# A change to a kernel

A Trainium2 kernel in raw Bass. Each change is traced through the code before it is run; then its result is given, and at the end why.

## The inputs

From the reference program:

~~~python
kernel_name = 'mk_conv_preact_d2_conv_nchw32_f63137'
_drawn_inputs = setup_inputs
def setup_inputs(seed: int = 0):
    np.random.seed(seed)
    _w = jnp.asarray
    def _rec_inputs():
        import jax
        import jax.numpy as jnp
        _gk = jax.random.key(seed)
        x = 7.22e-05 + 1 * jax.random.normal(jax.random.fold_in(_gk, 1), (4, 32, 256, 256), jnp.float32)
        return x
    x = _rec_inputs()
    def _L0_conv_setup():
        import jax, jax.numpy as jnp
        import numpy as np
        PI = np.pi
        EPS_A = 0.0001
        def _frft_1d(x, a):
            a = jnp.clip(a, EPS_A, 2.0 - EPS_A)
            N = x.shape[-1]
            x = jnp.fft.ifftshift(x, axes=-1)
            alpha = a * PI / 2.0
            tan_a2 = jnp.tan(a * PI / 4.0)
            sin_a = jnp.sin(alpha)
            n = jnp.arange(N, dtype=jnp.float32) - N // 2
            c1 = jnp.exp(-1j * PI * n ** 2 * tan_a2 / N)
            c2 = jnp.exp(-1j * PI * n ** 2 / (N * sin_a))
            y = jnp.fft.ifft(jnp.fft.fft(x * c1, axis=-1) * c2, axis=-1)
            y = y * c1 / jnp.sqrt(jnp.abs(sin_a) + 1e-12)
            return jnp.fft.fftshift(y, axes=-1)
        def _frft2d(x, ax, ay):
            y = _frft_1d(x, ay)
            y = jnp.swapaxes(_frft_1d(jnp.swapaxes(y, -1, -2), ax), -1, -2)
            return y
        key = jax.random.key(seed)
        kx, = jax.random.split(key, 1)
        B, C, H, W = (4, 32, 256, 256)
        x = jax.random.normal(kx, (B, C, H, W), dtype=jnp.float32)
        alpha = jnp.float32(0.5)
        w = jnp.zeros((C, 2 * C), dtype=jnp.float32)
        w = w.at[jnp.arange(C), jnp.arange(C)].set(1.0)
        return {'x': x, 'alpha': alpha, 'w': w}
    _L0_conv_all = _L0_conv_setup()
    _L0_conv_in = {k: v for k, v in _L0_conv_all.items() if k in ('alpha', 'w', )}
    del _L0_conv_all
    def _L1_conv_setup():
        import jax, jax.numpy as jnp
        import numpy as np
        key = jax.random.key(seed)
        k1, k2 = jax.random.split(key)
        x = jax.random.normal(k1, (8, 32, 252, 252), dtype=jnp.float32)
        weight = jax.random.normal(k2, (32, 32, 5, 5), dtype=jnp.float32)
        return {'x': x, 'weight': weight}
    _L1_conv_all = _L1_conv_setup()
    _L1_conv_in = {k: v for k, v in _L1_conv_all.items() if k in ('weight', )}
    del _L1_conv_all
    return {
        "x": x,
        "L0_conv_alpha": _L0_conv_in["alpha"],
        "L0_conv_w": _L0_conv_in["w"],
        "L1_conv_weight": _L1_conv_in["weight"],
    }
def setup_inputs(seed=0):
    import zlib
    import numpy as np
    out = dict(_drawn_inputs(seed))
    spreads = {}
    factors = {}
    for name, (base, spread) in spreads.items():
        noise = np.random.default_rng([zlib.crc32(name.encode()), seed]).standard_normal(out[name].shape)
        drawn = base * np.exp(spread * noise) if base else spread * noise
        out[name] = jnp.asarray(drawn.astype(out[name].dtype))
    for name, factor in factors.items():
        out[name] = (out[name] * factor).astype(out[name].dtype)
    return out
~~~

## The kernel

This version passes the check below. Parts that the changes do not touch are left out, as marked.

~~~python
from contextlib import ExitStack
import numpy as np
import concourse.bass as bass
from concourse import mybir
P = 128
F32 = mybir.dt.float32
F16 = mybir.dt.float16
I32 = mybir.dt.int32
ALU = mybir.AluOpType
ACT = mybir.ActivationFunctionType
AX_X = mybir.AxisListType.X
PI = float(np.float32(np.pi))
PI_LOW = float(np.pi - np.float64(np.float32(np.pi)))
HALF_PI = float(np.float32(np.pi / 2))
HALF_PI_LOW = float(np.pi / 2 - np.float64(np.float32(np.pi / 2)))
TWO_PI_A = 6.28125
TWO_PI_B = float(np.float32(2 * np.pi - TWO_PI_A))
TWO_PI_C = float(np.float32(2 * np.pi - TWO_PI_A - np.float64(np.float32(2 * np.pi - TWO_PI_A))))
ROUND = 12582912.0
X_SCALE = 64.0
G_SCALE = 4096.0
ROW_SCALE = 64.0
W_SCALE = 128.0
EPS = 1e-5
def frft_conv_kernel(nc, x, alpha, grid_sq, dft_cos, dft_sin, mix_w, conv_w, tap, quad_mean, out, pol_dram, x1_dram):
    B, C, H, W = x.shape
    Q = P // C
    NB = H // P
    EW, OW = W // 2 + 1, W // 2 - 1
    NBLK = H // Q
    WP = W + 4
    KT = 5
    CB = 5
    NCH = B * C
    NPAIRS = NCH // 2
    NGROUP = NPAIRS // 2
    NU = H // (2 * Q)
    NCHUNK = H // (4 * Q)
    SLOTS = 6
    RAWS = 6
    WIDE = 36
    LINKS1 = 7
    LINKS2 = 14
    assert P == Q * C and NB == 2 and C == 32 and NU == 32 and NCHUNK == 16
    MIX = C + 6
    STAT2 = MIX + NU // 2
    CONV = STAT2 + 6
    FIRST, LAST = -10, CONV + 2 * B * NCHUNK + 1
    with ExitStack() as ctx:
        def sb(name, shape, dt=F32):
            return ctx.enter_context(nc.sbuf_tensor(name, shape, dt))
        psum = ctx.enter_context(nc.psum_tensor("psum", [P, 8, 512], F32))
        arena = sb("arena", [P, SLOTS * 6 * W])
        polin = arena[:, 0:SLOTS * 4 * W].rearrange("p (s j t w) -> p s j t w", s=SLOTS, j=2, t=2)
        res = arena[:, SLOTS * 4 * W:SLOTS * 6 * W].rearrange("p (s j w) -> p s j w", s=SLOTS, j=2)
        dft = arena[:, 0:1024].rearrange("p (s k m) -> p s k m", s=2, k=2)
        kern = arena[:, 1024:3072].rearrange("p (s k n) -> p s k n", s=2, k=2)
# ... lines 58 to 64 left out
        Z = sb("Z", [P, 2, 2, 2, 2, H], F16)
# ... lines 66 to 70 left out
        mid = sb("mid", [1, 2, 3, EW], F16)
# ... lines 72 to 76 left out
        mixw = sb("mixw", [P, 2, P])
# ... lines 78 to 86 left out
        ang_s = sb("ang_s", [P, 3, 3])
        sc = sb("sc", [P, 16])
        bst1 = sb("bst1", [P, 8, 6])
        mv1 = sb("mv1", [P, 2, 2])
        gw1 = sb("gw1", [P, 4, 2])
        gn1 = sb("gn1", [P, 2, 4])
        bst2 = sb("bst2", [P, NU, 6])
        gn2 = sb("gn2", [P, 2, 16])
        wmax = sb("wmax", [P, 3])
        names = """consts_in dft_in mats_in w_in setup_p setup_v setup_a setup_mm g_ready parts_done gcol_hi gcol_lo gcol_ready gfull_hi gfull_lo gfull_ready sum_ready mid_in link
            st1_bn st1_v st1_p st1_read st1_a link1 norm_done fold_done raw_hi raw_lo
            s1_mm z_hi z_lo zmid_in0 zmid_in1 s2_mm odd_done y_free sq_done sum_done r_done d_done p_done rec_done q_done u_done sgn_done ang_done
            pol_out0 pol_out1 pol_out2 pol_out3 mix_mm x1_done st2_done
            gn2_v gn2_p gn2_read gn2_a gn2_done link2 w_ready
            xc_in0 xc_in1 xc_n xc_pad xc_extra xc_dif xc_hi xc_lo cv_mm cv_part cv_free cv_out0 cv_out1""".split()
        names += [f"{n}{i}" for n in ("pol_in", "res_in", "x1_out") for i in range(SLOTS)] + [f"raw_in{i}" for i in range(RAWS)]
        S = {n: ctx.enter_context(nc.semaphore(n)) for n in names}
        def wait(eng, name, n):
            if n > 0:
                eng.wait_ge(S[name], n)
        def channel(m):
            return 0 <= m < NCH
        def wide(m):
            return m < WIDE
        def row_halves(m):
            return raw[:, m // 2 % RAWS, m % 2].rearrange("p k (f w) -> p f k w", f=2)
        def group_at(n, first):
            s, r = divmod(n - first, 4)
            return s if r == 0 and 0 <= s < NGROUP else None
        def units_at(n):
            b, r = divmod(n - MIX, C)
            return [NU * b + 2 * r + e for e in range(2)] if 0 <= b < B and r < NU // 2 else []
        def chunk_at(n, ago):
            k, r = divmod(n - CONV + ago, 2)
            return k if r == 0 and 0 <= k < B * NCHUNK else None
        def stat2_at(n, first):
            b, r = divmod(n - STAT2 - first, C)
            return b if r == 0 and 0 <= b < B else None
        def copies(u):
            return {0: ((0, 0, 1, 0),), 1: ((3, NBLK, 0, 0),), NU - 2: ((2, NBLK, 1, 3),), NU - 1: ((1, NBLK, 0, 3),)}.get(u, ())
        def stored(unit):
            mine = range(unit % SLOTS, unit + 1, SLOTS)
            return 16 * sum(2 + len(copies(v % NU)) for v in mine)
        def loads(k, slots):
            return 16 * (k // slots + 1)
# ... lines 132 to 139 left out
        GCOL = ((0, 0, EW), (3 * EW, 1, OW))
        def gcol_part(j):
            base, first, n = GCOL[j]
            part = parts[:, j, :].rearrange("p (i n) -> p i n", i=2)[:, :, first:first + n]
            return (part, *(Gcol[:, t, base + n:base + 3 * n].rearrange("p (i n) -> p i n", i=2) for t in range(2)))
        g_rows = [full.rearrange("p (i n) -> p i n", i=2) for full in (g_sum, parts[:, 2, :])]
        def minus_im(j):
            base, _, n = GCOL[j]
            return [Gcol[:, t, base:base + n] for t in range(2)]
        block = ctx.enter_context(nc.Block())
        @block.sync
        def _(sp):
            sp.dma_start(grid[:, 0, :], grid_sq).then_inc(S["consts_in"], 16)
            sp.dma_start(sc[:, 0:1], alpha.to_broadcast([P, 1])).then_inc(S["consts_in"], 16)
            sp.dma_start(dft[:, 0, :, :], dft_cos.rearrange("(k p) m -> p k m", p=P)).then_inc(S["dft_in"], 16)
            sp.dma_start(dft[:, 1, :, :], dft_sin.rearrange("(k p) m -> p k m", p=P)).then_inc(S["dft_in"], 16)
            def load_raw(p):
                if wide(2 * (p - RAWS)):
                    wait(sp, "raw_lo", 2 * (p - RAWS) + 2)
                else:
                    wait(sp, "fold_done", p - RAWS + 1 - WIDE // 2)
                g = p % (C // 2)
                sp.dma_start(raw[:, p % RAWS], x_rows[p // (C // 2), :, 2 * g:2 * g + 2]).then_inc(S[f"raw_in{p % RAWS}"], 16)
            load_raw(0)
            load_raw(1)
            sp.dma_start(convw_raw[:, 0:2], conv_w).then_inc(S["w_in"], 16)
            sp.dma_start(mixw[:, :, :], mix_w).then_inc(S["mats_in"], 16)
            sp.dma_start(tapm[:, :, :], tap).then_inc(S["mats_in"], 16)
            sp.dma_start(quadm[:, :], quad_mean).then_inc(S["mats_in"], 16)
            for p in range(2, RAWS):
                load_raw(p)
# ... lines 171 to 182 left out
            def store_x1(u):
                b, r, s = u // NU, u % NU, u % SLOTS
                sp.wait_ge(S["x1_done"], u + 1)
                for j in range(2):
                    k, q = divmod(2 * r + j + 1, Q)
                    sp.dma_start(x1_blocks[b, :, q, k:k + 3 * (NBLK // Q) + 1:NBLK // Q, :], res[:, s, j, :])\
                        .then_inc(S[f"x1_out{s}"], 16)
                for q, k, j, of in copies(r):
                    sp.dma_start(x1_blocks[b, :, q, k, :], res[of::Q, s, j, :]).then_inc(S[f"x1_out{s}"], 16)
            def store_pol(m):
                sp.wait_ge(S["ang_done"], m + 1)
                sp.dma_start(pol_rows[m], pol[:, m % 4].rearrange("p h t w -> p h (t w)")).then_inc(S[f"pol_out{m % 4}"], 16)
            def load_mid(m):
                sp.wait_ge(S["z_lo"], m + 1)
                wait(sp, "s2_mm", m - 1)
                for gt in range(2):
                    sp.dma_start(Zmid[4 * gt:4 * gt + 4, m % 2, :], Z[0:1, m % 2, 1].rearrange("p t i r -> p (t i r)")).then_inc(S[f"zmid_in{m % 2}"], 16)
            def load_chunk(k):
                cb, e = divmod(k, NCHUNK)
                if e == 0:
                    for s in range(SLOTS):
                        sp.wait_ge(S[f"x1_out{s}"], stored(max(u for u in range((cb + 1) * NU) if u % SLOTS == s)))
                wait(sp, "xc_lo", k - 1)
                sp.dma_start(x1t[:, k % 2, 0:CB, 1:1 + W], x1_dram[cb, :, 4 * e:4 * e + CB, :]).then_inc(S[f"xc_in{k % 2}"], 16)
            def store_out(k):
                cb, e = divmod(k, NCHUNK)
                for h in range(2):
                    sp.wait_ge(S["cv_free"], 2 * k + h + 1)
                    for j in range(2):
                        r = 16 * e + 8 * j + 4 * h
                        sp.dma_start(out[cb, :, r:r + Q, :], outs[:, h, j, :]).then_inc(S[f"cv_out{h}"], 16)
            def load_weights(b):
                sp.wait_ge(S["w_ready"], 2 * b)
                sp.dma_start(convw_raw[:, 0:2], conv_w).then_inc(S["w_in"], 16)
            def load_gmid(r):
                gt, zt, ri = r // 4, r // 2 % 2, r % 2
                sp.dma_start(Gmid[r:r + 1, 0:EW], mid[0:1, gt, 2 * ri, :]).then_inc(S["mid_in"], 16)
                sp.dma_start(Gmid[r:r + 1, EW:2 * EW], mid[0:1, gt, 1 - ri, :]).then_inc(S["mid_in"], 16)
            for n in range(FIRST, LAST + 2):
                if 8 <= n < 16:
                    sp.wait_ge(S["g_ready"], 2)
                    sp.wait_ge(S["setup_p"], 1)
                    load_gmid(n - 8)
                if units_at(n - 1):
                    store_x1(units_at(n - 1)[1])
                if chunk_at(n, 4) is not None:
                    load_chunk(chunk_at(n, 4))
                for u in units_at(n + 2):
                    load_unit(u)
                if channel(n) and not wide(n):
# ... lines 233 to 246 left out
        def _(pool):
            G = nc.gpsimd
            G.memset(Zmid[:, :, :], 0.0)
            G.memset(Gmid[:, :], 0.0).then_inc(S["setup_p"], 1)
            def full_table_lo():
                pool.wait_ge(S["gfull_hi"], 1)
                for k, rows in enumerate(g_rows):
                    ins = G.tensor_tensor(Gfull[:, 1, k, 1:3, :], rows, Gfull[:, 0, k, 1:3, :], ALU.subtract)
                ins.then_inc(S["gfull_lo"], 1)
            def folded_table_lo():
                pool.wait_ge(S["gcol_hi"], 1)
                for j in range(2):
                    part, hi, lo = gcol_part(j)
                    ins = G.tensor_tensor(lo, part, hi, ALU.subtract)
                ins.then_inc(S["gcol_lo"], 1)
            def channel_lo(m):
                p, c = divmod(m, 2)
                pool.wait_ge(S["raw_hi"], m + 1)
                if wide(m):
                    G.tensor_tensor(split[:, p % 2, 1, :, c], row_halves(m), split[:, p % 2, 0, :, c], ALU.subtract)\
                        .then_inc(S["raw_lo"], 1)
                    return
                f = fold[:, p % 2, :, c].rearrange("p f k w -> p f (k w)")
                hi, lo = (split[:, p % 2, t, :, c].rearrange("p f k w -> p f (k w)") for t in range(2))
                G.tensor_tensor(lo, f, hi, ALU.subtract).then_inc(S["raw_lo"], 1)
            def normalise_pair(p):
                pool.wait_ge(S["link1"], (p // 2 + 1) * LINKS1)
                a = raw[:, p % RAWS].rearrange("p c k w -> p (c k w)")
                G.tensor_scalar(a, a, gn1[:, 0, p % 4:p % 4 + 1], gn1[:, 1, p % 4:p % 4 + 1], ALU.mult, ALU.add)\
                    .then_inc(S["norm_done"], 1)
            def chunk_differences(k):
                buf = x1t[:, k % 2]
                pool.wait_ge(S["xc_pad"], k + 1)
                G.tensor_tensor(buf[:, 5, :], buf[:, 2, :], buf[:, 3, :], ALU.subtract).then_inc(S["xc_extra"], 1)
                G.tensor_tensor(buf[:, 0, :], buf[:, 0, :], buf[:, 1, :], ALU.subtract)
                pool.wait_ge(S["xc_extra"], k + 1)
                G.tensor_tensor(buf[:, 2:5:2, :], buf[:, 2:5:2, :], buf[:, 1:4:2, :], ALU.subtract).then_inc(S["xc_dif"], 1)
            def chunk_lo(k):
                pool.wait_ge(S["xc_hi"], k + 1)
                G.tensor_tensor(conv_in[:, k % 2, 1], x1t[:, k % 2], conv_in[:, k % 2, 0], ALU.subtract).then_inc(S["xc_lo"], 1)
            def sum_of_squares(m):
                pool.wait_ge(S["sq_done"], m + 1)
                G.tensor_tensor(sq[:, m % 2, 0], sq[:, m % 2, 0], sq[:, m % 2, 1], ALU.add).then_inc(S["sum_done"], 1)
            def quotient(m):
                d = sq[:, m % 2, 0]
                pool.wait_ge(S["rec_done"], m + 1)
                G.tensor_tensor(sq[:, m % 2, 1], rec[:, m % 2:m % 2 + 1, :].to_broadcast([P, 2, W]), d[:, ::-1, :], ALU.mult)\
                    .then_inc(S["q_done"], 1)
                pool.wait_ge(S["q_done"], m + 1)
                G.tensor_tensor(pol[:, m % 4, :, 1, :], trf[:, m % 4, :, 0, :], sq[:, m % 2, 1], ALU.mult).then_inc(S["u_done"], 1)
            def denominator(m):
                pool.wait_ge(S["r_done"], m + 1)
                G.tensor_tensor(sq[:, m % 2, 0], sq[:, m % 2, 1], pol[:, m % 4, :, 0, :], ALU.add).then_inc(S["d_done"], 1)
                pool.wait_ge(S["d_done"], m + 1)
                G.tensor_tensor(rec[:, m % 2], sq[:, m % 2, 0, 0], sq[:, m % 2, 0, 1], ALU.mult).then_inc(S["p_done"], 1)
# ... lines 302 to 321 left out
        def _(act):
            A = nc.scalar
            def root_of_variance1(s):
                act.wait_ge(S["st1_v"], 3 * s + 3)
                A.activation(gw1[:, 1, :], gw1[:, 0, :], ACT.Sqrt).then_inc(S["st1_a"], 1)
            act.wait_ge(S["setup_v"], 1)
            A.activation(grid[:, 0, :], grid[:, 1, :], ACT.Sin).then_inc(S["setup_a"], 1)
            act.wait_ge(S["setup_v"], 2)
            A.activation(grid[:, 1, :], grid[:, 1, :], ACT.Sin).then_inc(S["setup_a"], 1)
            root_of_variance1(0)
            def full_table_hi():
                act.wait_ge(S["sum_ready"], 1)
                for k, rows in enumerate(g_rows):
                    ins = A.copy(Gfull[:, 0, k, 1:3, :], rows)
                ins.then_inc(S["gfull_hi"], 1)
            def full_table_minus():
                act.wait_ge(S["gfull_lo"], 1)
                for t in range(2):
                    ins = A.activation(Gfull[:, t, :, 0, :], Gfull[:, t, :, 2, :], ACT.Copy, scale=-1.0)
                ins.then_inc(S["gfull_ready"], 1)
            def folded_table_hi():
                for j in range(2):
                    part, hi, lo = gcol_part(j)
                    ins = A.copy(hi, part)
                ins.then_inc(S["gcol_hi"], 1)
            def folded_table_minus():
                act.wait_ge(S["gcol_lo"], 1)
                for j in range(2):
                    _, hi, lo = gcol_part(j)
                    for im, to in zip((hi[:, 1, :], lo[:, 1, :]), minus_im(j)):
                        ins = A.activation(to, im, ACT.Copy, scale=-1.0)
                ins.then_inc(S["gcol_ready"], 1)
            def root_of_variance2(b):
                g = gn2[:, b % 2]
                act.wait_ge(S["gn2_v"], 4 * b + 3)
                A.activation(g[:, 5:6], g[:, 4:5], ACT.Sqrt).then_inc(S["gn2_a"], 1)
# ... lines 358 to 367 left out
            def rows_hi(m):
                act.wait_ge(S["s1_mm"], m + 1)
                wait(act, "s2_mm", m - 1)
                A.copy(Z[:, m % 2, :, 0].rearrange("p f i r -> p f (i r)"), psum[:, 0:2, :])\
                    .then_inc(S["z_hi"], 1)
            def odd_part(m):
                act.wait_ge(S["s2_mm"], m + 1)
                wait(act, "ang_done", m - 3)
                A.copy(odd[:, m % 2], psum[:, 2:4, 2 * EW:512])
                A.copy(trf[:, m % 4, :, :, 0:EW:EW - 1], psum[:, 2:4, 0:2 * EW]
                       .rearrange("p j (i w) -> p j i w", i=2)[:, :, :, 0:EW:EW - 1]).then_inc(S["odd_done"], 1)
            def squares(m):
                act.wait_ge(S["y_free"], m + 1)
                wait(act, "u_done", m - 1)
                for i in range(2):
                    ins = A.activation(sq[:, m % 2, i], trf[:, m % 4, :, i, :], ACT.Square)
                ins.then_inc(S["sq_done"], 1)
            def root(m):
                act.wait_ge(S["sum_done"], m + 1)
                wait(act, f"pol_out{m % 4}", 16 * (m // 4))
                A.activation(pol[:, m % 4, :, 0, :], sq[:, m % 2, 0], ACT.Sqrt, bias=tiny[:, 0:1])
                A.activation(sq[:, m % 2, 1], trf[:, m % 4, :, 1, :], ACT.Abs).then_inc(S["r_done"], 1)
            def angle(m):
                act.wait_ge(S["u_done"], m + 1)
                A.activation(pol[:, m % 4, :, 1, :], pol[:, m % 4, :, 1, :], ACT.Arctan)
                A.activation(trf[:, m % 4, :, 1, :], trf[:, m % 4, :, 1, :], ACT.Sign).then_inc(S["sgn_done"], 1)
            def normalise_x1(k):
                b = k // NCHUNK
                act.wait_ge(S[f"xc_in{k % 2}"], loads(k, 2))
                act.wait_ge(S["gn2_done"], b + 1)
                A.activation(x1t[:, k % 2, 0:CB, 1:1 + W], x1t[:, k % 2, 0:CB, 1:1 + W], ACT.Identity,
                             bias=gn2[:, b % 2, 12:13], scale=gn2[:, b % 2, 11:12]).then_inc(S["xc_n"], 1)
            def chunk_hi(k):
                act.wait_ge(S["xc_dif"], k + 1)
                wait(act, "cv_mm", 3 * k - 3)
                A.copy(conv_in[:, k % 2, 0], x1t[:, k % 2]).then_inc(S["xc_hi"], 1)
            def rows_out(k, h):
                b = k // NCHUNK
                act.wait_ge(S["cv_mm"], 3 * k + 2 * h + 1)
                wait(act, f"cv_out{h}", 32 * k)
                A.activation(outs[:, h], psum[:, 5 + 2 * h, :].rearrange("p (j w) -> p j w", j=2), ACT.Identity,
                             bias=gn2[:, b % 2, 8:9], scale=gn2[:, b % 2, 9:10]).then_inc(S["cv_part"], 1)
# ... lines 410 to 442 left out
        def _(dve):
            V = nc.vector
            chain = [0]
            def link(ins):
                chain[0] += 1
                ins.then_inc(S["link"], 1)
                dve.wait_ge(S["link"], chain[0])
            def link1(ins, s, n):
                ins.then_inc(S["link1"], 1)
                dve.wait_ge(S["link1"], s * LINKS1 + n)
            def channel_stats(m):
                p, c = divmod(m, 2)
                dve.wait_ge(S[f"raw_in{p % RAWS}"], loads(p, RAWS))
                V.bn_stats(bst1[:, m % 8, :], raw[:, p % RAWS, c].rearrange("p k w -> p (k w)")).then_inc(S["st1_bn"], 1)
            mean, var, root1, work1 = gw1[:, 2, :], gw1[:, 0, :], gw1[:, 1, :], gw1[:, 3, :]
            def spread1(s):
                dve.wait_ge(S["st1_bn"], 4 * s + 4)
                for g in range(2):
                    k = 4 * (s % 2) + 2 * g
                    ins = V.bn_aggr(mv1[:, g, :], bst1[:, k:k + 2, :].rearrange("p c s -> p (c s)"))
                ins.then_inc(S["st1_v"], 1)
            def mean1(s):
                dve.wait_ge(S["st1_p"], 2 * s + 1)
                V.tensor_copy(mean, sums1[:, 0:4:2])
                V.tensor_copy(var, sums1[:, 1:4:2]).then_inc(S["st1_read"], 1)
                dve.wait_ge(S["st1_read"], s + 1)
                link1(V.tensor_tensor(work1, mv1[:, :, 0], mean, ALU.subtract), s, 1)
                V.tensor_tensor(work1, work1, work1, ALU.mult).then_inc(S["st1_v"], 1)
            def var1(s):
                dve.wait_ge(S["st1_p"], 2 * s + 2)
                ins = V.scalar_tensor_tensor(var, sums1_sq, EPS, var, ALU.add, ALU.add)
                ins.then_inc(S["st1_v"], 1)
            def scale1(s):
                k = 2 * (s % 2)
                dve.wait_ge(S["st1_a"], s + 1)
                link1(V.reciprocal(work1, root1), s, 2)
                link1(V.tensor_tensor(work1, work1, var, ALU.mult), s, 3)
                link1(V.tensor_tensor(work1, work1, root1, ALU.add), s, 4)
                link1(V.tensor_scalar(work1, work1, 0.5, None, ALU.mult), s, 5)
                link1(V.reciprocal(gn1[:, 0, k:k + 2], work1), s, 6)
                V.scalar_tensor_tensor(gn1[:, 1, k:k + 2], mean, -1.0, gn1[:, 0, k:k + 2], ALU.mult, ALU.mult)\
                    .then_inc(S["link1"], 1)
            V.memset(ones[:, :], 1.0 / P)
            V.memset(tiny[:, :], 2.0 ** -60)
            dve.wait_ge(S["consts_in"], 16 * 2)
            a = sc[:, 1:2]
            link(V.tensor_scalar(a, sc[:, 0:1], float(np.float32(1e-4)), float(np.float32(2.0 - 1e-4)), ALU.max, ALU.min))
# ... lines 490 to 520 left out
            for part in (TWO_PI_A, TWO_PI_B, TWO_PI_C):
                link(V.scalar_tensor_tensor(th, kk, -part, th, ALU.mult, ALU.add))
            V.tensor_scalar(kk, th, 3.1415925, -3.1415925, ALU.min, ALU.max).then_inc(S["setup_v"], 1)
            dve.wait_ge(S["setup_a"], 1)
            dve.wait_ge(S["setup_v"], 1)
            link(V.scalar_tensor_tensor(kk, kk, -1.0, kk, ALU.mult, ALU.max))
            V.tensor_scalar(kk, kk, -1.0, HALF_PI, ALU.mult, ALU.add).then_inc(S["setup_v"], 1)
            dve.wait_ge(S["setup_a"], 2)
            sin_, cos_ = th, kk
            link(V.tensor_scalar(sc[:, 10:12], sin_[:, 2:4], -1.0, None, ALU.mult))
            dve.wait_ge(S["dft_in"], 32)
            for t in range(2):
                for k in range(2):
                    V.tensor_scalar(kern[:, t, k, 0:256], dft[:, t, k, :], cos_[:, 2 + k:3 + k], None, ALU.mult)
                    ins = V.tensor_scalar(kern[:, t, k, 256:512], dft[:, t, k, :], sc[:, 10 + k:11 + k], None, ALU.mult)
            ins.then_inc(S["g_ready"], 1)
            link(V.tensor_scalar(sc[:, 12:14], cos_[:, 0:2], G_SCALE / W, None, ALU.mult))
            V.tensor_scalar(sc[:, 14:16], sin_[:, 0:2], G_SCALE / W, None, ALU.mult).then_inc(S["setup_v"], 1)
            for m in range(4):
                channel_stats(m)
            spread1(0)
            dve.wait_ge(S["setup_v"], 3)
            dve.wait_ge(S["mats_in"], 48)
            V.tensor_scalar(mixw[:, 0, :], mixw[:, 0, :], sc[:, 9:10], 1.0 / (ROW_SCALE * G_SCALE), ALU.mult, ALU.mult)
            link(V.tensor_scalar(mixw[:, 1, :], mixw[:, 1, :], -2.0 / float(np.pi), None, ALU.mult))
            dve.wait_ge(S["setup_mm"], 1)
            rc, rs = cos_[:, 4:260], sin_[:, 4:260]
            work = [[part_tmp[:, 4 * j + n, :] for n in range(4)] + [parts[:, j, 0:256], parts[:, j, 256:512]]
                    for j in range(3)]
            for j, (t0, t1, ur, ui, gr, gi) in enumerate(work):
                V.tensor_scalar(t0, psum[:, j, 0:256], sc[:, 12 + j // 2:13 + j // 2], None, ALU.mult)
                ins = V.tensor_scalar(t1, psum[:, j, 0:256], sc[:, 14 + j // 2:15 + j // 2], None, ALU.mult)
            link(ins)
            mean1(0)
            for j, (t0, t1, ur, ui, gr, gi) in enumerate(work):
                V.scalar_tensor_tensor(ur, psum[:, j, 256:512], sc[:, 14 + j // 2:15 + j // 2], t0, ALU.mult, ALU.add)
                ins = V.scalar_tensor_tensor(ui, psum[:, j, 256:512], sc[:, 12 + j // 2:13 + j // 2], t1,
                                             ALU.mult, ALU.subtract)
            link(ins)
            var1(0)
            for t0, t1, ur, ui, gr, gi in work:
                V.tensor_tensor(gr, ur, rc, ALU.mult)
                V.tensor_tensor(t1, ui, rs, ALU.mult)
                V.tensor_tensor(gi, ui, rc, ALU.mult)
                ins = V.tensor_tensor(t0, ur, rs, ALU.mult)
            link(ins)
            scale1(0)
            for t0, t1, ur, ui, gr, gi in work:
                V.tensor_tensor(gr, gr, t1, ALU.add)
                ins = V.tensor_tensor(gi, gi, t0, ALU.subtract)
            ins.then_inc(S["parts_done"], 1)
            dve.wait_ge(S["parts_done"], 1)
            link(V.tensor_tensor(g_sum, parts[:, 0, :], parts[:, 1, :], ALU.add))
            rows = g_rows
            for j in range(2):
                ins = V.tensor_scalar(Grow[:, 0, j], rows[j], ROW_SCALE / G_SCALE, None, ALU.mult)
            ins.then_inc(S["sum_ready"], 1)
            link(V.tensor_copy(mid[0:1, 0, 0:2, :], rows[1][0:1, :, 0:EW]))
            V.tensor_tensor(mid[0:1, 1, 0:2, :], rows[1][0:1, :, 0:EW], mid[0:1, 0, 0:2, :], ALU.subtract)
            for j in range(2):
                ins = V.scalar_tensor_tensor(Grow[:, 1, j], rows[j], ROW_SCALE / G_SCALE, Grow[:, 0, j], ALU.mult, ALU.subtract)
            link(ins)
            V.tensor_scalar(mid[0:1, :, 2, :], mid[0:1, :, 1, :], -1.0, None, ALU.mult).then_inc(S["g_ready"], 1)
            def fold_pair(p):
                k, s = p % 2, p % RAWS
                if not wide(2 * (p - 2)):
                    wait(dve, "raw_lo", 2 * (p - 2) + 2)
                dve.wait_ge(S["norm_done"], p + 1)
                a = raw[:, s].rearrange("p c k w -> p (c k) w")
                e = fold[:, k].rearrange("p f c k w -> p f (c k) w")
                V.tensor_copy(e[:, :, :, 0].rearrange("p f n -> p n f"), a[:, :, 0:P + 1:P])
                V.tensor_tensor(e[:, 0, :, 1:P], a[:, :, 1:P], a[:, :, W - 1:P:-1], ALU.add)
                V.tensor_tensor(e[:, 1, :, 1:P], a[:, :, 1:P], a[:, :, W - 1:P:-1], ALU.subtract).then_inc(S["fold_done"], 1)
            def rows_lo(m):
                dve.wait_ge(S["z_hi"], m + 1)
                V.tensor_tensor(Z[:, m % 2, :, 1].rearrange("p f i r -> p f (i r)"), psum[:, 0:2, :],
                                Z[:, m % 2, :, 0].rearrange("p f i r -> p f (i r)"), ALU.subtract).then_inc(S["z_lo"], 1)
            def full_rows(m):
                dve.wait_ge(S["s2_mm"], m + 1)
                wait(dve, "ang_done", m - 3)
                V.tensor_copy(trf[:, m % 4].rearrange("p j i w -> p j (i w)"), psum[:, 2:4, :]).then_inc(S["y_free"], 1)
            def butterflies(m):
                dve.wait_ge(S["odd_done"], m + 1 - WIDE)
                ev = psum[:, 2:4, 0:2 * EW].rearrange("p j (i w) -> p j i w", i=2)[:, :, :, 1:EW - 1]
                od = odd[:, m % 2].rearrange("p j (i w) -> p j i w", i=2)
                V.tensor_tensor(trf[:, m % 4, :, :, 1:EW - 1], ev, od, ALU.add)
                V.tensor_tensor(trf[:, m % 4, :, :, W - 1:EW - 1:-1], ev, od, ALU.subtract).then_inc(S["y_free"], 1)
            def reciprocal(m):
                dve.wait_ge(S["p_done"], m + 1)
                V.reciprocal(rec[:, m % 2], rec[:, m % 2]).then_inc(S["rec_done"], 1)
            def sum_of_squares(m):
                dve.wait_ge(S["sq_done"], m + 1)
                V.tensor_tensor(sq[:, m % 2, 0], sq[:, m % 2, 0], sq[:, m % 2, 1], ALU.add).then_inc(S["sum_done"], 1)
            def signed_angle(m):
                dve.wait_ge(S["sgn_done"], m + 1)
                V.scalar_tensor_tensor(pol[:, m % 4, :, 1, :], pol[:, m % 4, :, 1, :], float(np.pi / 4), trf[:, m % 4, :, 1, :],
                                       ALU.subtract, ALU.mult).then_inc(S["ang_done"], 1)
            def add_mixed(u):
                s = u % SLOTS
                dve.wait_ge(S["mix_mm"], u + 1)
                dve.wait_ge(S[f"res_in{s}"], loads(u, SLOTS))
                V.tensor_tensor(res[:, s], psum[:, 4, :].rearrange("p (j w) -> p j w", j=2), res[:, s], ALU.add)\
                    .then_inc(S["x1_done"], 1)
                dve.wait_ge(S["x1_done"], u + 1)
                V.bn_stats(bst2[:, u % NU, :], res[:, s].rearrange("p j w -> p (j w)")).then_inc(S["st2_done"], 1)
            def pad_x1(k):
                buf = x1t[:, k % 2]
                dve.wait_ge(S["xc_n"], k + 1)
                V.tensor_copy(buf[:, 0:CB, 0:W + 4:W + 3], buf[:, 0:CB, 2:4])
                V.tensor_copy(buf[:, 0:CB, W + 1:W + 3], buf[:, 0:CB, W - 1:W - 3:-1]).then_inc(S["xc_pad"], 1)
            def add_middle(k):
                b = k // NCHUNK
                dve.wait_ge(S["cv_mm"], 3 * k + 2)
                for h in range(2):
                    dve.wait_ge(S["cv_part"], 2 * k + h + 1)
                    V.scalar_tensor_tensor(outs[:, h], psum[:, 6, :].rearrange("p (j w) -> p j w", j=2), gn2[:, b % 2, 9:10],
                                           outs[:, h], ALU.mult, ALU.add).then_inc(S["cv_free"], 1)
            def link2(ins, b, n):
                ins.then_inc(S["link2"], 1)
                dve.wait_ge(S["link2"], b * LINKS2 + n)
            def spread2(b):
                g = gn2[:, b % 2]
                dve.wait_ge(S["st2_done"], (b + 1) * NU)
                V.bn_aggr(g[:, 0:2], bst2[:, :, :].rearrange("p j s -> p (j s)")).then_inc(S["gn2_v"], 1)
            def mean2(b):
                g = gn2[:, b % 2]
                dve.wait_ge(S["gn2_p"], 3 * b + 1)
                V.tensor_copy(g[:, 2:4], sums2[:, 0:2]).then_inc(S["gn2_read"], 1)
                dve.wait_ge(S["gn2_read"], 2 * b + 1)
                link2(V.tensor_tensor(g[:, 6:7], g[:, 0:1], g[:, 2:3], ALU.subtract), b, 1)
                V.tensor_tensor(g[:, 7:8], g[:, 6:7], g[:, 6:7], ALU.mult).then_inc(S["gn2_v"], 1)
            def var2(b):
                g = gn2[:, b % 2]
                dve.wait_ge(S["gn2_p"], 3 * b + 2)
                ins = V.scalar_tensor_tensor(g[:, 4:5], sums2[:, 2:3], EPS, g[:, 3:4], ALU.add, ALU.add)
                ins.then_inc(S["gn2_v"], 1)
            def scale2(b):
# ... lines 658 to 662 left out
                link2(V.tensor_scalar(g[:, 10:11], g[:, 6:7], 0.5, None, ALU.mult), b, 5)
                V.tensor_tensor(wmax[:, 1:2], wmax[:, 0:1], g[:, 10:11], ALU.add).then_inc(S["gn2_v"], 1)
                link2(V.reciprocal(g[:, 7:8], g[:, 10:11]), b, 6)
                link2(V.tensor_scalar(g[:, 11:12], g[:, 7:8], X_SCALE, None, ALU.mult), b, 7)
                V.scalar_tensor_tensor(g[:, 12:13], g[:, 2:3], -1.0, g[:, 11:12], ALU.mult, ALU.mult).then_inc(S["gn2_done"], 1)
                dve.wait_ge(S["w_in"], 16 * (b + 1))
                V.scalar_tensor_tensor(convw_raw[:, 0:2, 3, :], tapm[:, :, :], g[:, 10:11], convw_raw[:, 0:2, 3, :],
                                       ALU.mult, ALU.add).then_inc(S["link2"], 1)
            def factor2(b):
                g = gn2[:, b % 2]
# ... lines 673 to 681 left out
            def weights(b):
                g, to = gn2[:, b % 2], convw[:, b % 2]
                wait(dve, "cv_mm", 3 * NCHUNK * (b - 1))
                V.tensor_scalar(to[:, 0], convw_raw[:, :, :, :], g[:, 14:15], None, ALU.mult).then_inc(S["w_ready"], 1)
                dve.wait_ge(S["w_ready"], 2 * b + 1)
                V.scalar_tensor_tensor(to[:, 1], convw_raw[:, :, :, :], g[:, 14:15], to[:, 0], ALU.mult, ALU.subtract)\
                    .then_inc(S["w_ready"], 1)
                V.tensor_copy(g[:, 15:16], g[:, 14:15]).then_inc(S["link2"], 1)
            for n in range(FIRST, LAST + 2):
                units = units_at(n)
                if chunk_at(n, 2) is not None:
                    pad_x1(chunk_at(n, 2))
                if group_at(n, -5):
                    mean1(group_at(n, -5))
                if group_at(n, -4):
                    var1(group_at(n, -4))
                if stat2_at(n, 0) is not None:
                    spread2(stat2_at(n, 0))
                if stat2_at(n, 1) is not None:
                    mean2(stat2_at(n, 1))
                if stat2_at(n, 2) is not None:
                    var2(stat2_at(n, 2))
# ... lines 704 to 712 left out
                    rows_lo(n)
                if channel(n - 4):
                    signed_angle(n - 4)
                if units:
                    add_mixed(units[0])
                if chunk_at(n, -2) is not None:
                    add_middle(chunk_at(n, -2))
                if group_at(n, -3):
                    scale1(group_at(n, -3))
                if 4 <= n + 10 < NCH:
                    channel_stats(n + 10)
                if channel(n - 1):
                    (full_rows if wide(n - 1) else butterflies)(n - 1)
                if units:
                    add_mixed(units[1])
                if group_at(n, -7):
                    spread1(group_at(n, -7))
                if n == 2:
                    dve.wait_ge(S["w_in"], 16)
                    V.tensor_reduce(wmax[:, 2:3], convw_raw[:, 0:2], mybir.AxisListType.XYZ, ALU.min)
                    link(V.tensor_reduce(wmax[:, 0:1], convw_raw[:, 0:2], mybir.AxisListType.XYZ, ALU.max))
                    V.scalar_tensor_tensor(wmax[:, 0:1], wmax[:, 2:3], -1.0, wmax[:, 0:1], ALU.mult, ALU.max)
                if stat2_at(n, 4) is not None:
                    factor2(stat2_at(n, 4))
                    weights(stat2_at(n, 4))
        @block.tensor
        def _(pe):
            T = nc.tensor
            pe.wait_ge(S["g_ready"], 1)
            for j, r, tables in ((0, 0, (0,)), (1, 0, (1,)), (2, 1, (0, 1))):
                terms = [(t, k) for t in tables for k in range(2)]
                for t, k in terms:
                    ins = T.matmul(psum[:, j, :], dft[:, t, k, P * r:P * r + P], kern[:, t, k, :],
                                   start=(t, k) == terms[0], stop=(t, k) == terms[-1])
            ins.then_inc(S["setup_mm"], 1)
            mixed = [0]
            sums_read = {}
            def bank_free():
                wait(pe, "x1_done", mixed[0])
                for name, n in sums_read.items():
                    wait(pe, name, n)
            def sum1(s, k):
                pe.wait_ge(S["st1_v"], 3 * s + 1 + k)
                bank_free()
                if k == 0:
                    ins = T.matmul(sums1, ones[:, :], mv1[:, :, :].rearrange("p g s -> p (g s)"), start=True, stop=True)
                else:
                    ins = T.matmul(sums1_sq, ones[:, :], gw1[:, 3, :], start=True, stop=True)
                ins.then_inc(S["st1_p"], 1)
                sums_read["st1_v"] = 3 * s + 2 + k
            def sum2(b, k):
                g = gn2[:, b % 2]
                pe.wait_ge(S["gn2_v"], 4 * b + (1, 2, 4)[k])
                bank_free()
                to, by, of = ((sums2[:, 0:2], quadm, g[:, 0:2]), (sums2[:, 2:3], quadm, g[:, 7:8]),
                              (sums2[:, 3:4], ones, wmax[:, 1:2]))[k]
                T.matmul(to, by[:, :], of, start=True, stop=True).then_inc(S["gn2_p"], 1)
                name, n = (("gn2_v", 4 * b + 2), ("gn2_v", 4 * b + 3), ("gn2_read", 2 * b + 2))[k]
                sums_read[name] = n
            def mix(u):
                s = u % SLOTS
                pe.wait_ge(S[f"pol_in{s}"], loads(u, SLOTS))
                bank_free()
                for t in range(2):
                    ins = T.matmul(psum[:, 4, :], mixw[:, t, :], polin[:, s, :, t, :], start=t == 0, stop=t == 1)
                ins.then_inc(S["mix_mm"], 1)
                mixed[0] += 1
            def first(m):
                k, c = m // 2 % 2, m % 2
                pe.wait_ge(S["raw_lo"], m + 1)
                wait(pe, "z_lo", m)
                for f in range(2):
                    terms = [(kb, xt, gt) for kb in range(NB) for xt, gt in ((0, 0), (0, 1), (1, 0))]
                    for kb, xt, gt in terms:
                        ins = T.matmul(psum[:, f, :], split[:, k, xt, f, c, kb, :], Grow[:, gt, kb].rearrange("p i r -> p (i r)"),
                                       start=(kb, xt, gt) == terms[0], stop=(kb, xt, gt) == terms[-1])
                ins.then_inc(S["s1_mm"], 1)
            def second(m):
                pe.wait_ge(S["z_lo"], m + 1)
                wait(pe, "y_free", m)
                if wide(m):
                    for j in range(2):
                        terms = [(f, ri, zt, gt) for f in range(2) for ri in range(2) for zt, gt in ((0, 0), (0, 1), (1, 0))]
                        for f, ri, zt, gt in terms:
                            ins = T.matmul(psum[:, 2 + j, :], Z[:, m % 2, f, zt, ri, P * j:P * j + P],
                                           Gfull[:, gt, f, 1 - ri:3 - ri, :].rearrange("p i n -> p (i n)"),
                                           start=(f, ri, zt, gt) == terms[0], stop=(f, ri, zt, gt) == terms[-1])
                    ins.then_inc(S["s2_mm"], 1)
                    return
                pe.wait_ge(S[f"zmid_in{m % 2}"], 2 * loads(m - WIDE, 2))
                for j in range(2):
                    for f, base, w, at in ((0, 0, EW, 0), (1, 3 * EW, OW, 2 * EW)):
                        dst = psum[:, 2 + j, at:at + 2 * w]
                        terms = [(ri, zt, gt) for ri in range(2) for zt, gt in ((0, 0), (0, 1), (1, 0))]
                        for ri, zt, gt in terms:
                            c0 = base + (1 - ri) * w
                            ins = T.matmul(dst, Z[:, m % 2, f, zt, ri, P * j:P * j + P], Gcol[:, gt, c0:c0 + 2 * w],
                                           start=(ri, zt, gt) == terms[0], stop=f == 1 and (ri, zt, gt) == terms[-1])
                        if f == 0:
                            ins = T.matmul(dst, Zmid[:, m % 2, P * j:P * j + P], Gmid[:, :], start=False, stop=True)
                ins.then_inc(S["s2_mm"], 1)
            def conv_part(k, j):
                b = k // NCHUNK
                pe.wait_ge(S["w_ready"], 2 * b + 2)
                pe.wait_ge(S["xc_lo"], k + 1)
                passes = [(kx, xt, wt) for kx in range(KT) for xt, wt in ((0, 0), (1, 0), (0, 1))]
                cut = len(passes) // 2
                for n, mine in ((0, passes), (1, passes[:cut])) if j == 0 else ((1, passes[cut:]), (2, passes)):
                    if n == 0:
                        wait(pe, "cv_part", 2 * k - 1)
                    if n == 1 and j == 0:
                        wait(pe, "cv_free", 2 * k)
                    if n == 2:
                        wait(pe, "cv_part", 2 * k)
                    blocks = (slice(0, 6, 5), slice(1, 4, 2), slice(2, 5, 2))[n]
                    for kx, xt, wt in mine:
                        ins = T.matmul(psum[:, 5 + n, :], convw[:, b % 2, wt, (0, 2, 1)[n], kx, :],
                                       conv_in[:, k % 2, xt, blocks, 4 - kx:4 - kx + W],
                                       start=(kx, xt, wt) == passes[0], stop=(kx, xt, wt) == passes[-1])
                    if n != 1 or j == 1:
                        ins.then_inc(S["cv_mm"], 1)
            sum1(0, 0)
            sum1(0, 1)
            pe.wait_ge(S["g_ready"], 2)
            for n in range(FIRST, LAST + 1):
                units = units_at(n)
                if n == 1:
                    pe.wait_ge(S["gfull_ready"], 1)
                if n == WIDE + 1:
                    pe.wait_ge(S["gcol_ready"], 1)
                    pe.wait_ge(S["mid_in"], 16 * 16)
                if channel(n):
                    first(n)
                if units:
                    mix(units[0])
                if channel(n - 1):
                    second(n - 1)
                    if units:
                        mix(units[1])
                for j in range(2):
                    if chunk_at(n, -j) is not None:
                        conv_part(chunk_at(n, -j), j)
                if units and not channel(n - 1):
                    mix(units[1])
                if group_at(n, -6):
                    sum1(group_at(n, -6), 0)
                if group_at(n, -5):
                    sum1(group_at(n, -5), 1)
                for after, k in ((0, 0), (1, 1), (3, 2)):
                    if stat2_at(n, after) is not None:
                        sum2(stat2_at(n, after), k)
def kernel(**inputs):
    import concourse.bacc as bacc
    from concourse.bass_utils import run_bass_kernel_spmd
    f32 = mybir.dt.float32
    x = np.ascontiguousarray(inputs["x"])
    B, C, H, W = x.shape
    Q = P // C
    w0 = np.asarray(inputs["L0_conv_w"])
    w1 = np.asarray(inputs["L1_conv_weight"])
    KT = w1.shape[-1]
# ... lines 874 to 891 left out
    grid_sq = np.concatenate([pos.reshape(2, P).T, frq.reshape(2, P).T, np.tile(pos, (P, 1))], axis=1).astype(np.float32)
# ... lines 893 to 899 left out
    args = [nc.dram_tensor(k, a.shape, f32, kind="ExternalInput").ap() for k, a in arrays.items()]
    args.append(nc.dram_tensor("out", x.shape, f32, kind="ExternalOutput").ap())
    args.append(nc.dram_tensor("pol_dram", (B, C, H, 2, W), f32, kind="Internal").ap())
    args.append(nc.dram_tensor("x1_dram", (B, P, H // Q + 1, W), f32, kind="Internal").ap())
# ... lines 904 to 907 left out
~~~

## The check

Each version is built for the chip and then run in the instruction-level simulator with its race detector on. The run must end, and the outputs must be finite and agree with the reference within bounds. A version can fail by a data race, a semaphore race, a deadlock, NaN or inf, wrong values, a read of memory that it has not written, or a refusal by the build. The simulator fills memory that was never written with NaN and refuses most reads of bytes that still belong to an earlier tile. The race detector takes semaphore waits and drains, with what follows from them, as order. Queue order serves between TensorE's matmuls and transposes, except in the row-tile case below; on another engine it does not order a compute instruction's write after an earlier compute instruction's read, whatever the distance. It also counts as data races, when nothing orders them, two engines on one PSUM bank and 32-partition quadrant, reads included; two matmuls from different row tiles of one tiling mode into one bank and quadrant; and two Pool instructions in which different Q7 cores both read or both write the same 16 partitions, the cores being counted from each operand's start partition. A wait on an engine's compute instruction covers its earlier compute instructions. Most reads of SBUF or PSUM bytes last written under another tensor's name are refused, padding included.

## Change 1, to the kernel above

~~~diff
--- before.py
+++ after.py
@@ -45,6 +45,7 @@
     MIX = C + 6
     STAT2 = MIX + NU // 2
     CONV = STAT2 + 6
+    ALONE = (B - 1) * NU
     FIRST, LAST = -10, CONV + 2 * B * NCHUNK + 1
     with ExitStack() as ctx:
         def sb(name, shape, dt=F32):
@@ -93,7 +94,7 @@
         bst2 = sb("bst2", [P, NU, 6])
         gn2 = sb("gn2", [P, 2, 16])
         wmax = sb("wmax", [P, 3])
-        names = """consts_in dft_in mats_in w_in setup_p setup_v setup_a setup_mm g_ready parts_done gcol_hi gcol_lo gcol_ready gfull_hi gfull_lo gfull_ready sum_ready mid_in link
+        names = """consts_in dft_in mats_in w_in setup_p setup_v setup_a setup_mm g_ready parts_done gcol_hi gcol_lo gcol_ready gfull_hi gfull_lo gfull_ready sum_ready mid_ready mid_in link
             st1_bn st1_v st1_p st1_read st1_a link1 norm_done fold_done raw_hi raw_lo
             s1_mm z_hi z_lo zmid_in0 zmid_in1 s2_mm odd_done y_free sq_done sum_done r_done d_done p_done rec_done q_done u_done sgn_done ang_done
             pol_out0 pol_out1 pol_out2 pol_out3 mix_mm x1_done st2_done
@@ -119,6 +120,8 @@
         def chunk_at(n, ago):
             k, r = divmod(n - CONV + ago, 2)
             return k if r == 0 and 0 <= k < B * NCHUNK else None
+        def mix_bank(u):
+            return 0 if u > ALONE and u % 2 else 4
         def stat2_at(n, first):
             b, r = divmod(n - STAT2 - first, C)
             return b if r == 0 and 0 <= b < B else None
@@ -220,7 +223,7 @@
                 sp.dma_start(Gmid[r:r + 1, EW:2 * EW], mid[0:1, gt, 1 - ri, :]).then_inc(S["mid_in"], 16)
             for n in range(FIRST, LAST + 2):
                 if 8 <= n < 16:
-                    sp.wait_ge(S["g_ready"], 2)
+                    sp.wait_ge(S["mid_ready"], 1)
                     sp.wait_ge(S["setup_p"], 1)
                     load_gmid(n - 8)
                 if units_at(n - 1):
@@ -543,6 +546,8 @@
             dve.wait_ge(S["mats_in"], 48)
             V.tensor_scalar(mixw[:, 0, :], mixw[:, 0, :], sc[:, 9:10], 1.0 / (ROW_SCALE * G_SCALE), ALU.mult, ALU.mult)
             link(V.tensor_scalar(mixw[:, 1, :], mixw[:, 1, :], -2.0 / float(np.pi), None, ALU.mult))
+            for m in range(4, 8):
+                channel_stats(m)
             dve.wait_ge(S["setup_mm"], 1)
             rc, rs = cos_[:, 4:260], sin_[:, 4:260]
             work = [[part_tmp[:, 4 * j + n, :] for n in range(4)] + [parts[:, j, 0:256], parts[:, j, 256:512]]
@@ -558,6 +563,7 @@
                                              ALU.mult, ALU.subtract)
             link(ins)
             var1(0)
+            spread1(1)
             for t0, t1, ur, ui, gr, gi in work:
                 V.tensor_tensor(gr, ur, rc, ALU.mult)
                 V.tensor_tensor(t1, ui, rs, ALU.mult)
@@ -565,6 +571,8 @@
                 ins = V.tensor_tensor(t0, ur, rs, ALU.mult)
             link(ins)
             scale1(0)
+            dve.wait_ge(S["link1"], LINKS1)
+            mean1(1)
             for t0, t1, ur, ui, gr, gi in work:
                 V.tensor_tensor(gr, gr, t1, ALU.add)
                 ins = V.tensor_tensor(gi, gi, t0, ALU.subtract)
@@ -574,13 +582,15 @@
             rows = g_rows
             for j in range(2):
                 ins = V.tensor_scalar(Grow[:, 0, j], rows[j], ROW_SCALE / G_SCALE, None, ALU.mult)
-            ins.then_inc(S["sum_ready"], 1)
-            link(V.tensor_copy(mid[0:1, 0, 0:2, :], rows[1][0:1, :, 0:EW]))
-            V.tensor_tensor(mid[0:1, 1, 0:2, :], rows[1][0:1, :, 0:EW], mid[0:1, 0, 0:2, :], ALU.subtract)
+            link(ins)
+            V.tensor_copy(sc[:, 4:5], sc[:, 9:10]).then_inc(S["sum_ready"], 1)
             for j in range(2):
                 ins = V.scalar_tensor_tensor(Grow[:, 1, j], rows[j], ROW_SCALE / G_SCALE, Grow[:, 0, j], ALU.mult, ALU.subtract)
-            link(ins)
-            V.tensor_scalar(mid[0:1, :, 2, :], mid[0:1, :, 1, :], -1.0, None, ALU.mult).then_inc(S["g_ready"], 1)
+            ins.then_inc(S["g_ready"], 1)
+            def middle_tables():
+                link(V.tensor_copy(mid[0:1, 0, 0:2, :], rows[1][0:1, :, 0:EW]))
+                link(V.tensor_tensor(mid[0:1, 1, 0:2, :], rows[1][0:1, :, 0:EW], mid[0:1, 0, 0:2, :], ALU.subtract))
+                V.tensor_scalar(mid[0:1, :, 2, :], mid[0:1, :, 1, :], -1.0, None, ALU.mult).then_inc(S["mid_ready"], 1)
             def fold_pair(p):
                 k, s = p % 2, p % RAWS
                 if not wide(2 * (p - 2)):
@@ -619,7 +629,7 @@
                 s = u % SLOTS
                 dve.wait_ge(S["mix_mm"], u + 1)
                 dve.wait_ge(S[f"res_in{s}"], loads(u, SLOTS))
-                V.tensor_tensor(res[:, s], psum[:, 4, :].rearrange("p (j w) -> p j w", j=2), res[:, s], ALU.add)\
+                V.tensor_tensor(res[:, s], psum[:, mix_bank(u), :].rearrange("p (j w) -> p j w", j=2), res[:, s], ALU.add)\
                     .then_inc(S["x1_done"], 1)
                 dve.wait_ge(S["x1_done"], u + 1)
                 V.bn_stats(bst2[:, u % NU, :], res[:, s].rearrange("p j w -> p (j w)")).then_inc(S["st2_done"], 1)
@@ -691,7 +701,7 @@
                 units = units_at(n)
                 if chunk_at(n, 2) is not None:
                     pad_x1(chunk_at(n, 2))
-                if group_at(n, -5):
+                if (group_at(n, -5) or 0) > 1:
                     mean1(group_at(n, -5))
                 if group_at(n, -4):
                     var1(group_at(n, -4))
@@ -719,15 +729,17 @@
                     add_middle(chunk_at(n, -2))
                 if group_at(n, -3):
                     scale1(group_at(n, -3))
-                if 4 <= n + 10 < NCH:
+                if 8 <= n + 10 < NCH:
                     channel_stats(n + 10)
                 if channel(n - 1):
                     (full_rows if wide(n - 1) else butterflies)(n - 1)
                 if units:
                     add_mixed(units[1])
-                if group_at(n, -7):
+                if (group_at(n, -7) or 0) > 1:
                     spread1(group_at(n, -7))
                 if n == 2:
+                    middle_tables()
+                if n == 4:
                     dve.wait_ge(S["w_in"], 16)
                     V.tensor_reduce(wmax[:, 2:3], convw_raw[:, 0:2], mybir.AxisListType.XYZ, ALU.min)
                     link(V.tensor_reduce(wmax[:, 0:1], convw_raw[:, 0:2], mybir.AxisListType.XYZ, ALU.max))
@@ -772,9 +784,13 @@
             def mix(u):
                 s = u % SLOTS
                 pe.wait_ge(S[f"pol_in{s}"], loads(u, SLOTS))
-                bank_free()
+                if u > ALONE:
+                    pe.wait_ge(S["z_lo"], NCH)
+                    pe.wait_ge(S["x1_done"], u - 1)
+                else:
+                    bank_free()
                 for t in range(2):
-                    ins = T.matmul(psum[:, 4, :], mixw[:, t, :], polin[:, s, :, t, :], start=t == 0, stop=t == 1)
+                    ins = T.matmul(psum[:, mix_bank(u), :], mixw[:, t, :], polin[:, s, :, t, :], start=t == 0, stop=t == 1)
                 ins.then_inc(S["mix_mm"], 1)
                 mixed[0] += 1
             def first(m):
@@ -831,8 +847,9 @@
                                        start=(kx, xt, wt) == passes[0], stop=(kx, xt, wt) == passes[-1])
                     if n != 1 or j == 1:
                         ins.then_inc(S["cv_mm"], 1)
-            sum1(0, 0)
-            sum1(0, 1)
+            for s in range(2):
+                sum1(s, 0)
+                sum1(s, 1)
             pe.wait_ge(S["g_ready"], 2)
             for n in range(FIRST, LAST + 1):
                 units = units_at(n)
@@ -847,16 +864,14 @@
                     mix(units[0])
                 if channel(n - 1):
                     second(n - 1)
-                    if units:
-                        mix(units[1])
+                if units:
+                    mix(units[1])
                 for j in range(2):
                     if chunk_at(n, -j) is not None:
                         conv_part(chunk_at(n, -j), j)
-                if units and not channel(n - 1):
-                    mix(units[1])
-                if group_at(n, -6):
+                if (group_at(n, -6) or 0) > 1:
                     sum1(group_at(n, -6), 0)
-                if group_at(n, -5):
+                if (group_at(n, -5) or 0) > 1:
                     sum1(group_at(n, -5), 1)
                 for after, k in ((0, 0), (1, 1), (3, 2)):
                     if stat2_at(n, after) is not None:
~~~

### Trace

1. Hunks in order.
 - `ALONE = (B - 1) * NU` = 96.
 - New semaphore `mid_ready`.
 - `mix_bank(u)`: PSUM bank 0 for odd u > 96, otherwise 4.
 - SP waits `mid_ready` 1 in place of `g_ready` 2 before `load_gmid`.
 - DVE setup gains `channel_stats(4..7)`, `spread1(1)`, a `link1` wait and `mean1(1)`.
 - `sum_ready` moves to a copy into `sc[:, 4:5]`; `g_ready` moves to the second `Grow` write; the `mid` work becomes `middle_tables`, called at n == 2.
 - `add_mixed` reads `mix_bank(u)`.
 - Loop guards on `mean1`, `spread1` and `sum1` become s > 1; `channel_stats` in the loop starts at m = 8; the wmax work moves to n == 4.
 - `mix` gets other waits and another bank for u > 96.
 - PE runs `sum1(1, *)` in the prologue, and `mix(units[1])` always precedes `conv_part`.

2. Counts of group 1. Increments of `st1_v`: `spread1(0)` 1, `mean1(0)` 2, `var1(0)` 3, `spread1(1)` 4, `mean1(1)` 5, `var1(1)` 6 (loop, n = 0), `spread1(2)` 7 (n = 1). PE `sum1(1,0)` waits 4, `sum1(1,1)` waits 5, `sum1(2,0)` waits 7 at n = 2. `st1_p` reaches 3 and 4 in the prologue; `mean1(1)` waits 3, `var1(1)` waits 4. Each group runs once: the old test was already false for s = 0, and the new guards drop exactly s = 1, whose calls are now explicit.

3. Do the prologue waits close a cycle? PE `sum1(1,0)` needs DVE up to `spread1(1)`, which needs `st1_p` 2 from the earlier `sum1(0,1)`. `scale1(0)` needs `st1_a` 1, and ACT's `root_of_variance1(0)` needs `setup_v` 2 and `st1_v` 3, both earlier on DVE. `mean1(1)` then needs `sum1(1,0)`, already issuable. `channel_stats(4..7)` waits `raw_in2`, `raw_in3` at 16; `load_raw(2)` and `load_raw(3)` wait `raw_lo` on values -6 and -4, so not at all. No cycle.

4. Shared statistics scratch. `spread1(1)` overwrites `mv1`: PE's read ended by `st1_p` 1, DVE's own read by the `link1` 1 wait. `mean1(1)` overwrites `mean`, `var` and `work1`, which `scale1(0)` reads last. Does anything order that? `st1_p` 3 goes back only to `spread1(1)`, which is too early. But `dve.wait_ge(S["link1"], LINKS1)` waits 7: one from `mean1(0)`, five linked in `scale1(0)`, and its final increment. That closes it. The next link in `mean1(1)` waits 7 + 1 = 8, correct.

5. `bst1`. m = 4..7 use slots 4..7; `spread1(1)` takes k = 4 and 6 after `st1_bn` 8. The loop resumes at n = -2 with m = 8, slot 0, whose reader `spread1(0)` is covered by the `st1_p` 1 wait. m = 12 (n = 2, slot 4) follows the `st1_p` 3 wait, which covers `spread1(1)`. `spread1(2)` at n = 1 waits 12, and m = 11 comes just above it in that iteration.

6. PSUM sums. `sum1(1,0)` waits `st1_v` 4, after the reads in `mean1(0)` and `var1(0)`; `sum1(1,1)` follows `mean1(1)`'s read at 5; `sum1(2,0)` needs 7, after `var1(1)`. The exact slices of `sums1` are on omitted lines. During `sum1(1, *)` DVE's setup reads of banks 0 to 2 are already over: `link(ins)` follows them before `var1(0)`.

7. `sum_ready` and `g_ready`. `link(ins)` waits on `Grow[:, 0]`, so the subtraction reading it is ordered, and the later copy's increment covers `g_sum`. `sc[:, 9:10]` was written in setup and already read for `mixw`; `sc[:, 4:5]` is overwritten after a full link wait, so earlier DVE uses are covered. No later printed line reads column 4. `g_ready` still reaches 2, on the last `Grow` write, which is what `first` needs. PE's bank 0 writes also stay behind DVE's setup reads through that wait.

8. `middle_tables`. The first copy is linked before the subtract, the subtract is linked before the negation, and `mid_ready` covers all three. SP asks at n = 8; DVE gives it at n = 2 and needs nothing from SP's n = 8. `mid_in` still totals 8 × 2 × 16 = 256 = `16 * 16`. Is `parts[:, 2, :]` intact at n = 2? Its declaration is on omitted lines; no printed write touches `parts` after setup. `gcol_part` reads the same tensor in functions needed only by n = 37. If it sits in the arena, the first unit loads come at n = 36. Nothing printed shows a clobber.

9. wmax at n == 4. The reader in `scale2` runs after n = 54 behind many DVE waits, and `w_in` 16 is the first load; `load_weights` waits on `w_ready`. `link` counts follow trace order, so the additional links remain consistent.

10. Bank 0. Batch 3 units run at n = 134 + r, u = 96 + 2r. mix(96) uses `bank_free`: x1_done 96 plus outstanding sum reads; batch 2's last `sum2` was at n = 121. mix(97) goes to bank 0 after `z_lo` 128: the last `rows_lo` read is then done, and it had waited `z_hi`, so ACT's read is done as well. x1_done 96 holds already. mix(98), bank 4, waits x1_done 97, covering unit 96's read. mix(99), bank 0, waits 98, covering unit 97's read. mix(127) waits 126, covering 125. DVE reading one bank while PE writes the other is no collision: the Trainium skill's PSUM page puts the hazard on the same bank and quadrant. Conv uses banks 5 to 7. Both mixes open with `start=t == 0`.

11. Sums after the split. `sum2(3,0)` is at n = 150, after u = 127, and `bank_free` waits x1_done 128, since `mixed[0]` still increments. `sum1` ended at n = 118. So omitting `sums_read` for u > 96 leaves no open read.

12. PE reorder. It matters only where `channel(n - 1)` is false, n = 134..149. mix(97) precedes `conv_part(37, 0)` and needs 96 units added, all by n = 117. mix(99) at n = 135 precedes `conv_part(37, 1)` and needs `add_mixed(97)`, which on DVE follows `add_middle(36)`; that needs cv_mm 110 from n = 133 on PE. DVE's `pad_x1(38)` at n = 134 needs chunk 38 loaded, behind `xc_lo` 37 and `chunk_hi(37)` with cv_mm 108. All earlier. `load_unit(97)` is issued at SP's n = 132; its body is omitted. No cycle.

13. Weighing. No fault appears on printed lines. The riskiest new access is `mean1(1)` overwriting `gw1`, closed by the `link1` wait on `LINKS1`; next is bank 0 reuse, closed by `z_lo` NCH and x1_done u - 1. Residual doubt is the placement of `parts` and column 4 of `sc`. The forecast is a pass.

Verdict before the run: it passes the check (chance of passing: 87 in 100).

### Result

The version passed the check.

## Why change 1 passed

A near version failed with a data race:

~~~text
RaceCondition: Single-core race (core 0)
WRITE(gw1) without proper synchronization with prior op READ(gw1) which is Activation instruction #3, but this WRITE is only synchronized with Activation instructions through #2.
Prior Instruction I-4971 : ACT Activation wait:S[st1_v]>=3 out=[dt.float32@gw1_set+2:[[8, 128], [1, 2]]] in=[dt.float32@gw1_set:[[8, 128], [1, 2]], 0, 1, 0] func=ActivationFunctionType.Sqrt  update:S[st1_a]++1
[cut]
~~~

From that version to this one:

~~~diff
--- before.py
+++ after.py
@@ -558,5 +558,4 @@
             link(ins)
             mean1(0)
-            spread1(1)
             for j, (t0, t1, ur, ui, gr, gi) in enumerate(work):
                 V.scalar_tensor_tensor(ur, psum[:, j, 256:512], sc[:, 14 + j // 2:15 + j // 2], t0, ALU.mult, ALU.add)
@@ -565,4 +564,5 @@
             link(ins)
             var1(0)
+            spread1(1)
             for t0, t1, ur, ui, gr, gi in work:
                 V.tensor_tensor(gr, ur, rc, ALU.mult)
@@ -572,4 +572,5 @@
             link(ins)
             scale1(0)
+            dve.wait_ge(S["link1"], LINKS1)
             mean1(1)
             for t0, t1, ur, ui, gr, gi in work:
~~~

The easiest place to break was the shared counter `st1_v`. ACT's `root_of_variance1(0)` waits for `3 * s + 3`, that is 3, and then takes the root of `gw1[:, 0, :]`, which DVE calls `var`. That wait holds only if the third increment is `var1(0)`'s, because `var1(0)` writes `var`.

In this version `spread1(0)` gives 1, `mean1(0)` 2, `var1(0)` 3, and `spread1(1)`, placed after `var1(0)`, gives 4. ACT's wait for 3 therefore covers the write, and PE's `sum1(1, 0)`, which waits for 4, gets the new group's statistics.

The near version had `spread1(1)` straight after `mean1(0)`. It gave the 3 and `var1(0)` gave 4, so the root was released before `var1(0)` wrote.

The message fits: the reader I-4971 is the `Sqrt` with `wait:S[st1_v]>=3` on `gw1`, ACT's third activation after the two `Sin`. The unnamed write is likely `var1(0)`: at that point DVE had waited for ACT only through `setup_a` 2, which is Activation #2, as the message says. Writes to `gw1` after `scale1(0)` would already have waited for `st1_a` 1.

The deciding rule comes from the code and the message: a wait counts increments and does not tell which instruction made them.

On a chip. No chip run of this version is shown, and a pass in the simulator leaves that open.

The trace in hindsight. Step 2 decided it: its count places `var1(0)` at 3 and `spread1(1)` at 4. Step 3 cites ACT's `st1_v` 3 only in search of a cycle, and no step names the early root as the danger. Step 13 instead ranks `mean1(1)` overwriting `gw1` as riskiest; the near message does not show that pair.

Step 11 is false in "`sum1` ended at n = 118": for group 31, `group_at(n, -6)` gives 118, but `group_at(n, -5)` gives 119. Its conclusion stands, since 119 is still before 134.

The result settles, in the simulator, the doubts about `parts`, column 4 of `sc`, and the slices of `sums1`. Steps 6, 7 and 8 leaned on left-out lines there, and step 12 on the left-out body of `load_unit`.

Step 12 also names the wrong chunk behind chunk 38's load: `load_chunk(38)` waits for `xc_lo` 37, which `chunk_lo(36)` gives after `chunk_hi(36)` with `cv_mm` 105, not `chunk_hi(37)` with 108. Its conclusion stands, since both counts are reached earlier.

To carry over. When a call that increments a shared counting semaphore is moved earlier, recount which instruction supplies each value that every engine waits for, and confirm that it is still the waited-for write or a later compute instruction of the same engine.
